# A change to a kernel

A Trainium2 kernel in raw Bass. Each change is traced through the code before it is run; then its result is given, and at the end why.

## The inputs

From the reference program:

~~~python
kernel_name = 'mk_conv_attn_hybrid_d2_conv_nchw512_r4_a742fb'
~~~

The reference program's inputs, by name, type and shape:

~~~text
x: float32 [4, 128, 16, 16]
L0_conv_gn_g: float32 [128]
L0_conv_gn_b: float32 [128]
L0_conv_pin_w: float32 [128, 128]
L0_conv_pin_b: float32 [128]
L0_conv_ln1_g: float32 [128]
L0_conv_ln1_b: float32 [128]
L0_conv_vproj_w: float32 [128, 128]
L0_conv_vproj_b: float32 [128]
L0_conv_mvp_w: float32 [128, 128]
L0_conv_mvp_b: float32 [128]
L0_conv_soff_w: float32 [128, 128]
L0_conv_soff_b: float32 [128]
L0_conv_attw_w: float32 [128, 64]
L0_conv_attw_b: float32 [64]
L0_conv_mop_w: float32 [128, 128]
L0_conv_mop_b: float32 [128]
L0_conv_dout_w: float32 [128, 128]
L0_conv_dout_b: float32 [128]
L0_conv_ln3_g: float32 [128]
L0_conv_ln3_b: float32 [128]
L0_conv_geglu_w: float32 [128, 1024]
L0_conv_geglu_b: float32 [1024]
L0_conv_dense_w: float32 [512, 128]
L0_conv_dense_b: float32 [128]
L0_conv_pout_w: float32 [128, 128]
L0_conv_pout_b: float32 [128]
L1_attn_wq: float32 [128, 128]
L1_attn_wk: float32 [128, 128]
L1_attn_wv: float32 [128, 128]
L1_attn_wproj: float32 [128, 128]
L1_ffn_gate_weight: float32 [16, 128]
L1_ffn_w1: float32 [16, 512, 128]
L1_ffn_w2: float32 [16, 128, 512]
~~~

## The kernel

This version passes the check below. Parts that the changes do not touch are left out, as marked.

~~~python
from contextlib import ExitStack
import concourse.bass as bass
from concourse import mybir
ALU = mybir.AluOpType
ACT = mybir.ActivationFunctionType
AX_X = mybir.AxisListType.X
F32 = mybir.dt.float32
BF16 = mybir.dt.bfloat16
F32R = mybir.dt.float32r
U32 = mybir.dt.uint32
I32 = mybir.dt.int32
P = 128
B, C, HW = 4, 128, 256
T = B * HW
TILES = T // P
HALF = T // 2
NH, DH, NP = 8, 16, 8
HP = NH * NP
GROUPS = 8
NK = 3
PARTS = 3
AH, AD = 8, 16
HROWS = 64
SPLIT = 3 * AD
PAIRS = AH // 2
E, TOPK, F = 16, 2, 512
FT = F // P
GE = 4
EPS = 1e-5
ROUND = 1.5 * 2 ** 23
def columns(**widths):
    at, where = 0, {}
    for name, n in widths.items():
        where[name] = (at, at + n)
        at += n
    return where, at
WAT, WTOTAL = columns(pin=C, vprojT=C, mvp=C, mopT=C, dout=C, soff=2 * HP, attw=HP,
                      geglu=2 * GE * P, denseT=GE * P, pout=C, wq=AH * HROWS, wk=AH * HROWS, wv=C, wproj=C, gate=E)
VAT, VTOTAL = columns(gn_g=1, gn_b=1, ln1_g=1, ln1_b=1, vproj_b=1, mop_b=1,
                      ln3_g=1, ln3_b=1, geglu_b=2 * GE, dense_b=1, pout_b=1)
RAT, RTOTAL = columns(mvp_b=C, soff_b=2 * HP, attw_b=HP, pin_b=C, dout_b=C)
def build(nc, x, weights, vectors, rows, w1_t, w2_t, out):
    with ExitStack() as ctx:
        def sb(name, shape, dt=F32):
            return ctx.enter_context(nc.sbuf_tensor(name, shape, dt))
        def sem(name):
            return ctx.enter_context(nc.semaphore(name))
        ps = ctx.enter_context(nc.psum_tensor("ps", [P, 8, 512], F32))
        ones_mean = sb("ones_mean", [P, P])
        ident = sb("ident", [P, P])
# ... lines 51 to 61 left out
        one_c = sb("one_c", [P, 1])
# ... lines 63 to 75 left out
        w1_h = sb("w1_h", [P, 2, F], F32R)
        w1_l = sb("w1_l", [P, 2, F], F32R)
        arena = sb("arena", [P, E * FT * P])
        w2_sb = arena[:, :].rearrange("f (n d) -> f n d", d=P)
        def W(name):
            a, b = WAT[name]
            return w_sb[:, a:b]
        def V(name, j=0):
            a, _ = VAT[name]
            return v_sb[:, a + j:a + j + 1]
        def R(name):
            a, b = RAT[name]
            return r_sb[:, a:b]
        def tok(name):
            return sb(name, [P, TILES, C])
# ... lines 91 to 97 left out
        t1_c = sb("t1_c", [P, T])
        hn = q_c
        gelu_g = sb("gelu_g", [P, 2, HALF])
        ff = sb("ff", [P, GE, T])
        x1_k = tok("x1_k")
        z1 = q_c
        o_c = xn
        x2_k = t1_k
        z2 = q_c
        x2_c = t1_c
# ... lines 108 to 128 left out
        proj = sb("proj", [P, TILES, 3 * HP])
# ... lines 130 to 154 left out
        qkp = [t[:, :, :].rearrange("c s (n t) -> c s n t", n=PAIRS) for t in (xm_h, xm_l)]
        v_k = sel[:, :, :, :].rearrange("k h p j -> k (h p j)").bitcast(F32)[:, 0:T].rearrange(
            "k (t c) -> k t c", c=C)
        v_wide = ff[:, :, :].rearrange("k a t -> k (a t)").rearrange("k (s t h c) -> k s t h c", s=2, t=2, h=AH)
        nmax = sb("nmax", [P, 2, AH])
        nmax_t = sb("nmax_t", [AH, 2, HW], F32R)
        prob_t = wk3[:, :, :, :].rearrange("q t n k -> q (t n k)")[:, 0:2 * 2 * HW].rearrange(
            "k (s c) -> k s c", s=2)
        o_raw = proj[:, :, :].rearrange("q t n -> q (t n)")[:, 0:2 * HW]
        inv_sum = sb("inv_sum", [P, 2, AH])
        o_tok = msda
        lg = sb("lg", [P, TILES, E])
# ... lines 167 to 175 left out
        gap = sb("gap", [P, TILES])
# ... lines 177 to 193 left out
        def sems(names):
            return [sem(n) for n in names.split()]
# ... lines 196 to 204 left out
        lns = {n: {k: sem(f"{n}_{k}") for k in ("var", "std", "rstd", "norm", "turned", "out")}
               for n in ("ln1", "ln3", "lna", "lnf")}
# ... lines 207 to 211 left out
        dist_mm, hot_ready, g_ready, g_free, prod_free = sems("dist_mm hot_ready g_ready g_free prod_free")
        msda_mm, msda_c_ready, out_mm, t1_ready, t1_mm, t1_c_ready = sems(
            "msda_mm msda_c_ready out_mm t1_ready t1_mm t1_c_ready")
        gate_mm, lin_mm, gelu_ready, ff_ready, x1_mm, x1_ready = sems(
            "gate_mm lin_mm gelu_ready ff_ready x1_mm x1_ready")
        qk_mm, high_ready, qk_ready, v_mm, v_ready, v_zeroed, v_placed = sems(
            "qk_mm high_ready qk_ready v_mm v_ready v_zeroed v_placed")
        sc_mm, nmax_ready, nt_mm, nmax_t_ready, st_mm, prob_ready, pv_mm = sems(
            "sc_mm nmax_ready nt_mm nmax_t_ready st_mm prob_ready pv_mm")
        o_raw_ready, turn_mm = sems("o_raw_ready turn_mm")
        inv_ready, o_ready, ot_mm, o_c_ready, ap_mm, x2_ready, x2_mm, x2_c_ready = sems(
            "inv_ready o_ready ot_mm o_c_ready ap_mm x2_ready x2_mm x2_c_ready")
        lg_mm, gap_ready, e2_ready, route_ready, rt_mm, route_t_ready, cnt_mm, cnt_read = sems(
# ... lines 225 to 227 left out
        hmean_ready, y_summed, y_rows_ready, y_mm, y_ready, moe_mm, y_out_ready = sems(
            "hmean_ready y_summed y_rows_ready y_mm y_ready moe_mm y_out_ready")
        def half(t, h):
            return t[:, h * HALF:(h + 1) * HALF]
        def four(t, h):
            return t[:, 4 * h:4 * h + 4, :].rearrange("k t c -> k (t c)")
        def rows4(t):
            return t.unsqueeze(1).to_broadcast([P, 4, P])
        def proj_ps(h):
            return ps[:, 4 * h:4 * h + 2, :].rearrange("k a (t n) -> k (a t) n", t=2)[:, :, 0:3 * HP]
        def val_ps(b):
            return ps[:, (6, 7, 2, 3)[b], 0:NK * C]
        def psum4(bank):
            return ps[:, bank, :].rearrange("k (t c) -> k t c", t=4)
        HOT_CREDIT, G_CREDIT, FREE_CREDIT, H_CREDIT, Y_CREDIT, O_CREDIT = 2, 3, 2, 2 * FT, 2, 1
        U_CREDIT = 5
        SLOTS = (6, 2, 4, 6, 2, 4, 2, 4)
        BACK = (5, 3, 3, 3, 3, 3, 2, 2)
        block = ctx.enter_context(nc.Block())
        @block.sync
        def _(sp):
            a, b1 = WAT["mvp"][1], WAT["attw"][1]
            for b in range(B):
                sp.dma_start(x_sb[:, b * HW:(b + 1) * HW], x[b]).then_inc(ld_x[b], 16)
            sp.dma_start(v_sb[:, :], vectors).then_inc(ld_v, 16)
            sp.dma_start(w_sb[:, 0:a], weights[:, 0:a]).then_inc(ld_wa, 16)
            sp.dma_start(r_sb[:, :], rows.to_broadcast([P, RTOTAL])).then_inc(ld_r, 16)
            sp.dma_start(w_sb[:, a:b1], weights[:, a:b1]).then_inc(ld_wb, 16)
            sp.dma_start(w_sb[:, b1:], weights[:, b1:]).then_inc(ld_wc, 16)
            for n in range(2):
                sp.dma_start(w1_sb[:, n, :], w1_t[n]).then_inc(ld_w1[n], 16)
            sp.wait_ge(g_ready, 4 * NH + G_CREDIT)
            sp.dma_start(w2_sb, w2_t).then_inc(ld_w2, 16)
            with sp.Fori(0, E // 2 - 1) as i:
                for n in range(2):
                    sp.wait_ge(w1_parted, 2 * i + n + 1)
                    sp.dma_start(w1_sb[:, n, :], w1_t[bass.ds(2 * i + 2 + n, 1)].rearrange("e d f -> (e d) f")).then_inc(
                        ld_w1[n], 16)
            for h in range(2):
                sp.wait_ge(y_out_ready, h + 1)
                sp.dma_start(out[2 * h:2 * h + 2].rearrange("b c l -> c b l"),
                             half(y_out, h).rearrange("c (b l) -> c b l", b=2)).then_inc(stored, 16)
            sp.wait_ge(stored, 32)
        @block.gpsimd
        def _(pool):
# ... lines 273 to 296 left out
            for k, (op, fill) in enumerate([(ALU.is_equal, 0.0), (ALU.not_equal, 1.0), (ALU.not_equal, 1.0)]):
                pool.wait_ge(sel_ready, k + 1)
                nc.gpsimd.affine_select(out=sel[:, :, :, :], in_=sel[:, :, :, :], compare_op=op, fill=fill, base=-NP * k,
                                        pattern=[[-32, 4], [-1, NP], [0, P]], channel_multiplier=1).then_inc(sel_ready, 1)
            def hat(out, at, k, spare, sided, ready):
                nc.gpsimd.tensor_scalar(out, at, 1.0 - k, 1.0, ALU.add, ALU.min)
                nc.gpsimd.tensor_scalar(spare, at, float(-k), 0.0, ALU.add, ALU.max).then_inc(sided, 1)
                pool.wait_ge(sided, 1)
                nc.gpsimd.tensor_tensor(out, out, spare, ALU.subtract).then_inc(ready, 1)
            spare = t1_k[:, :, 0:HP]
            pool.wait_ge(proj_ready, 4)
            hat(hat_x[:, :, :], proj[:, :, 0:HP], 0, spare, x_sided, hat_x_ready)
            pool.wait_ge(hat_x_ready, 1)
            pool.wait_ge(rest_ready, 1)
            hat(hat_y[:, 2, :, :], y_rest[:, :, :], 2, spare, y_sided, hat_y2_ready)
            pool.wait_ge(x1_mm, TILES)
            for slot in range(2):
                nc.gpsimd.memset(v_wide[:, slot, :, :, :], 0.0).then_inc(v_zeroed, 1)
                pool.wait_ge(v_zeroed, slot + 1)
                for i in range(4):
                    nc.gpsimd.memset(v_wide[:, slot, :, i::4, 32 * i + AD:32 * i + AD + 1], 1.0)
            def place_values(b, slot):
                for i in range(4):
                    ins = nc.gpsimd.tensor_tensor(
                        v_wide[:, slot, :, i::4, 32 * i:32 * i + AD],
                        v_k[:, bass.ds(2 * b, 2), :].rearrange("k t (h d) -> k t h d", h=AH)[:, :, i::4, :],
                        one_c[:, 0:1].unsqueeze(2).unsqueeze(3).to_broadcast([P, 2, 2, AD]), ALU.mult)
                ins.then_inc(v_placed, 1)
            pool.wait_ge(v_ready, 2)
            place_values(0, 0)
            place_values(1, 1)
            with pool.Fori(1, B // 2) as i:
                for n in range(2):
                    pool.wait_ge(pv_mm, 2 * AH * i + AH * n - AH + FREE_CREDIT)
                    place_values(2 * i + n, n)
            nc.gpsimd.memset(chosen_b[:, :, :], 0.0).then_inc(pool_step, 1)
            for h in range(2):
                pool.wait_ge(lns["lnf"]["out"], h + 1)
                nc.gpsimd.tensor_copy(half(z2_h, h).bitcast(F32R), half(z2, h)).then_inc(z2_parted, 1)
            for h in range(2):
                pool.wait_ge(z2_parted, h + 1)
                nc.gpsimd.tensor_tensor(half(z2_l, h), half(z2, h), half(z2_h, h), ALU.subtract).then_inc(z2_parted, 1)
            with pool.Fori(0, E // 2) as i:
                for n in range(2):
                    pool.wait_ge(ld_w1[n], 16 * i + 16)
                    pool.wait_ge(h_mm, 2 * FT * i + FT * n + FT)
                    nc.gpsimd.tensor_tensor(w1_h[:, n, :], w1_sb[:, n, :],
                                            one_c[:, 0:1].to_broadcast([P, F]), ALU.mult).then_inc(w1h_ready, 1)
# ... lines 345 to 347 left out
        CONSTS = 7
        VALUE_ORDER = (2, 3, 0, 1)
        @block.scalar
        def _(act):
            def ln_std_of(s, halves=(0, 1)):
                for h in halves:
                    act.wait_ge(s["var"], h + 1)
                    nc.scalar.activation(ln_std[:, 4 * h:4 * h + 4], ln_mv[:, 4 * h:4 * h + 4, 1], ACT.Sqrt,
                                         bias=eps_c[:, 0:1]).then_inc(s["std"], 1)
            def ln_out(s, bank, dst, gain=1.0, bias=0.0, halves=(0, 1)):
                for h in halves:
                    act.wait_ge(s["turned"], 4 * (h + 1))
                    nc.scalar.activation(half(dst, h), ps[:, bank + h, :], ACT.Identity,
                                         scale=gain, bias=bias).then_inc(s["out"], 1)
# ... lines 362 to 386 left out
            def value_rows(s, b):
                return s[:, b, :, :, :].rearrange("r h k d -> r k h d")
            def first_part(n, b):
                act.wait_ge(val_mm, n + 1)
                nc.scalar.activation(value_rows(val_p[0], b), val_ps(b).rearrange("r (k h d) -> r k h d", k=NK, h=NH),
                                     ACT.Copy).then_inc(val_p0, 1)
# ... lines 393 to 398 left out
            def one_hots(i, u, which=range(NP // 2)):
                act.wait_ge(g_ready, 4 * i + 2 * u + 1)
                for c in which:
                    act.wait_ge(dist_mm, 8 * i + 4 * u + c + 1)
                    nc.scalar.activation(hot[:, u, 2 * c:2 * c + 2, :, :],
                                         ps[:, 2 * (c % 2):2 * (c % 2) + 2, :].rearrange("r p (b q) -> r p b q", b=B),
                                         ACT.Relu, scale=-1.0, bias=one_less_sq[:, 0:1]).then_inc(hot_ready, 1)
# ... lines 406 to 419 left out
            def keep(src_bank, dst, normed, ready):
                for h in range(2):
                    act.wait_ge(normed, 4 * (h + 1))
                    nc.scalar.activation(four(dst, h), ps[:, src_bank + h, :], ACT.Copy).then_inc(ready, 1)
# ... lines 424 to 428 left out
            for n in range(2 * GE):
# ... lines 430 to 437 left out
                if n == 3:
                    for g in range(2):
                        act.wait_ge(t1_mm, 4 * (g + 1))
                        nc.scalar.activation(half(t1_c, g), ps[:, 4 + g, :], ACT.Copy).then_inc(t1_c_ready, 1)
            def high_parts(b, slot, n):
                act.wait_ge(qk_mm, 4 * b + n + 1)
                q_or_k, pairs = n % 2, slice(2 * (n // 2), 2 * (n // 2) + 2)
                nc.scalar.activation(qkp[q_or_k][:, slot, pairs, :],
                                     ps[:, 6 + n % 2, :].rearrange("c (n t) -> c n t", n=2), ACT.Identity,
                                     scale=high_by[:, q_or_k:q_or_k + 1]).then_inc(high_ready, 1)
            def exp_scores(b, h):
                act.wait_ge(st_mm, AH * b + h + 1)
                act.wait_ge(pv_mm, AH * b + h + 1)
                nc.scalar.activation(prob_t[:, h % 2, :], ps[:, 2 + h % 2, :], ACT.Exp).then_inc(prob_ready, 1)
            def attend(b, slot, last):
                for h in range(AH):
                    exp_scores(b, h)
                    if h in (0, 1) and not last:
                        for n in (2 * h, 2 * h + 1):
                            high_parts(b + 1, 1 - slot, n)
                act.wait_ge(pv_mm, AH * b + AH + FREE_CREDIT)
                nc.scalar.activation(o_raw, ps[:, 4, :], ACT.Copy).then_inc(o_raw_ready, 1)
            ln_std_of(lns["lna"], (0,))
            ln_out(lns["lna"], 4, z1, halves=(0,))
            act.wait_ge(dve_consts, 2)
# ... lines 463 to 468 left out
            for h in range(2):
                act.wait_ge(v_mm, 4 * (h + 1))
                nc.scalar.activation(v_k[:, 4 * h:4 * h + 4, :].rearrange("k t c -> k (t c)"), ps[:, 4 + h, :],
                                     ACT.Copy).then_inc(v_ready, 1)
            keep(2, x1_k, lns["lna"]["norm"], x1_ready)
            with act.Fori(0, B // 2 - 1) as i:
# ... lines 475 to 478 left out
            for h in range(2):
                act.wait_ge(ot_mm, 4 * (h + 1))
                nc.scalar.activation(half(o_c, h), ps[:, 4 + h, :], ACT.Copy).then_inc(o_c_ready, 1)
            ln_std_of(lns["lnf"])
            ln_out(lns["lnf"], 2, z2)
            keep(0, x2_k, lns["lnf"]["norm"], x2_ready)
            for h in range(2):
                act.wait_ge(x2_mm, 4 * (h + 1))
                nc.scalar.activation(half(x2_c, h), ps[:, 6 + h, :], ACT.Copy).then_inc(x2_c_ready, 1)
            act.wait_ge(gap_ready, 1)
            nc.scalar.activation(e2[:, :], gap[:, :], ACT.Exp).then_inc(e2_ready, 1)
            nc.scalar.activation(table_junk[:, :], eps_c[:, :], ACT.Silu)
            with act.Fori(0, E // 2) as i:
# ... lines 492 to 500 left out
        def _(dve):
            count = [0]
            def link(ins):
                count[0] += 1
                ins.then_inc(dve_step, 1)
                dve.wait_ge(dve_step, count[0])
            def ln_stats(s, src, h):
                for t in range(4 * h, 4 * h + 4):
                    ins = nc.vector.bn_stats(ln_st[:, t, :], src[:, t, :])
                link(ins)
                for t in range(4 * h, 4 * h + 4):
                    ins = nc.vector.bn_aggr(ln_mv[:, t, :], ln_st[:, t, :])
                ins.then_inc(s["var"], 1)
            def summed(bank):
                return ps[:, bank:bank + 2, :].rearrange("k a (t c) -> k (a t) c", c=C)
            def norm(s, bank, done):
                for h in range(2):
                    dve.wait_ge(done, 4 * (h + 1))
                    ln_stats(s, summed(bank), h)
                ln_apply(s, summed(bank))
            def ln_apply(s, src, halves=(0, 1)):
                for h in halves:
                    dve.wait_ge(s["std"], h + 1)
                    nc.vector.reciprocal(ln_rstd[:, 4 * h:4 * h + 4], ln_std[:, 4 * h:4 * h + 4]).then_inc(s["rstd"], 1)
                    dve.wait_ge(s["rstd"], h + 1)
                    dve.wait_ge(s["var"], h + 1)
                    for t in range(4 * h, 4 * h + 4):
                        nc.vector.tensor_scalar(nrm[:, t, :], src[:, t, :], ln_mv[:, t, 0:1], ln_rstd[:, t:t + 1],
                                                ALU.subtract, ALU.mult).then_inc(s["norm"], 1)
# ... lines 530 to 594 left out
            def by_head(t):
                return t[:, :, :].rearrange("q t (h p) -> q t h p", p=NP)
# ... lines 597 to 661 left out
            for n in range(2 * GE):
# ... lines 663 to 665 left out
                nc.vector.scalar_tensor_tensor(out=half(ff[:, j, :], h), in0=ps[:, 6 + n % 2, :],
                                               scalar=V("geglu_b", j), in1=gelu_g[:, n % 2, :],
                                               op0=ALU.add, op1=ALU.mult).then_inc(ff_ready, 1)
            dve.wait_ge(x1_mm, 4)
            ln_stats(lns["lna"], summed(2), 0)
            ln_apply(lns["lna"], summed(2), (0,))
            nc.vector.memset(gap[:, 4:5], 0.0).then_inc(prob_ready, FREE_CREDIT)
            nc.vector.memset(gap[:, 5:6], 0.0).then_inc(pv_mm, FREE_CREDIT)
            nc.vector.memset(gap[:, 6:7], 0.0).then_inc(o_raw_ready, O_CREDIT)
            nc.vector.memset(gap[:, 7:8], 0.0).then_inc(o_ready, O_CREDIT)
            def parts(b, slot, n):
                dve.wait_ge(high_ready, 4 * b + n + 1)
                q_or_k, pairs = n % 2, slice(2 * (n // 2), 2 * (n // 2) + 2)
                to = qkp[q_or_k][:, slot, pairs, :]
                nc.vector.scalar_tensor_tensor(out=to, in0=ps[:, 6 + n % 2, :].rearrange("c (n t) -> c n t", n=2),
                                               scalar=raw_by[:, q_or_k:q_or_k + 1], in1=to.bitcast(F32),
                                               op0=ALU.mult, op1=ALU.add).then_inc(qk_ready, 1)
            def row_max(b, h):
                dve.wait_ge(sc_mm, AH * b + h + 1)
                nc.vector.tensor_reduce(nmax[:, :, h], ps[:, h % 2, :].rearrange("q (t k) -> q t k", t=2),
                                        AX_X, ALU.max, negate=True).then_inc(nmax_ready, 1)
            def max_rows(b, slot):
                dve.wait_ge(nt_mm, b + 1)
                nc.vector.tensor_copy(nmax_t[:, slot, :], ps[0:AH, 0, 0:HW]).then_inc(nmax_t_ready, 1)
            def attend(b, slot, last):
                if not last:
                    for n in range(4):
                        parts(b + 1, 1 - slot, n)
                    for h in range(AH):
                        row_max(b + 1, h)
                    max_rows(b + 1, 1 - slot)
                dve.wait_ge(turn_mm, b + 1)
                o_ps = ps[:, 5, :].rearrange("q (t h c) -> q t h c", t=2, h=AH)
                nc.vector.reciprocal(inv_sum[:, :, :], o_ps[:, :, :, AD]).then_inc(inv_ready, 1)
                dve.wait_ge(inv_ready, b + 1)
                nc.vector.tensor_tensor(o_tok[:, bass.ds(2 * b, 2), :, :], o_ps[:, :, :, 0:AD],
                                        inv_sum[:, :, :].unsqueeze(3).to_broadcast([P, 2, AH, AD]),
                                        ALU.mult).then_inc(o_ready, 1)
            dve.wait_ge(x1_mm, 8)
            ln_stats(lns["lna"], summed(2), 1)
            dve.wait_ge(dve_consts, 2)
# ... lines 707 to 721 left out
            nc.vector.memset(lmax[:, 0:1], 0.0).then_inc(h_mm, H_CREDIT)
            nc.vector.memset(lmax[:, 1:2], 0.0).then_inc(h_used, U_CREDIT)
            nc.vector.memset(lmax[:, 2:3], 0.0).then_inc(y_mm, Y_CREDIT)
            norm(lns["lnf"], 0, ap_mm)
            dve.wait_ge(lg_mm, 1)
            link(nc.vector.tensor_copy(lg[:, :, :], ps[:, 4, 0:TILES * E].rearrange("t (n e) -> t n e", e=E)))
            for t in range(TILES):
                ins = nc.vector.max(top[:, t, :], lg[:, t, :])
            link(ins)
            nc.vector.tensor_tensor(gap[:, :], top[:, :, 1], top[:, :, 0], ALU.subtract).then_inc(gap_ready, 1)
            for t in range(TILES):
                ins = nc.vector.max_index(top_i[:, t, :], top[:, t, :], lg[:, t, :])
# ... lines 734 to 743 left out
            def masked(e, n):
                dve.wait_ge(h_mm, FT * e + FT)
                for h in range(2):
                    dve.wait_ge(mb_mm, 2 * e + h + 1)
                    mask = ps[:, 2 * h if isinstance(e, int) and e == 0 else 0, :]
                    nc.vector.tensor_tensor(half(xm_h[:, n, :], h), half(z2_h, h), mask, ALU.mult)
                    nc.vector.tensor_tensor(half(xm_l[:, n, :], h), half(z2_l, h), mask,
                                            ALU.mult).then_inc(xm_ready, 1)
# ... lines 752 to 765 left out
            def expert_pair(i, first, last):
                masked(2 * i + 1, 1)
                if not first:
                    means(2 * i - 1, 1)
                if not last:
                    masked(2 * i + 2, 0)
                means(2 * i, 0)
# ... lines 773 to 801 left out
        def _(pe):
            def turn(s, bank, halves=(0, 1)):
                for t in range(4 * halves[0], 4 * halves[-1] + 4):
                    pe.wait_ge(s["norm"], t + 1)
                    nc.tensor.transpose(ps[:, bank + t // 4, P * (t % 4):P * (t % 4) + P], nrm[:, t, :],
                                        ident[:, :]).then_inc(s["turned"], 1)
            def tile_of(bank, t):
                return ps[:, bank + t // 4, P * (t % 4):P * (t % 4) + P]
# ... lines 810 to 838 left out
            def proj_bias(h):
                for j in range(2):
                    nc.tensor.matmul(proj_ps(h)[:, 2 * j:2 * j + 2, :], ident[:, :], r_proj, start=True, stop=False,
                                     skip_group_check=True)
# ... lines 843 to 852 left out
            def values(b):
                o = val_ps(b).rearrange("r (k c) -> r k c", k=NK)
                nc.tensor.matmul(o[:, 0:2, :], ident[:, :], b_val.unsqueeze(1).to_broadcast([P, 2, P]),
                                 start=True, stop=False, skip_group_check=True)
                nc.tensor.matmul(o[:, 2, :], ident_less[:, :], b_val, start=False, stop=False, skip_group_check=True)
                for k in range(NK):
                    rows_k = P if k < 2 else P - 1
                    first = b * HW + k
                    ins = nc.tensor.matmul(o[0:rows_k, k, :], q_c[:, first:first + 2 * rows_k - 1:2], w_val,
                                           start=False, stop=True, skip_group_check=True)
                ins.then_inc(val_mm, 1)
# ... lines 864 to 879 left out
            def distances(i, u, c):
                pe.wait_ge(hot_ready, 8 * i + 4 * u + c + 1)
                for p in (2 * c, 2 * c + 1):
                    ins = nc.tensor.matmul(ps[:, 2 * (c % 2) + p % 2, :],
                                           sel[:, bass.ds(i % 4, 1), p, :].rearrange("k h j -> k (h j)"),
                                           terms_t[:, bass.ds(i // 4, 1), u * HALF:(u + 1) * HALF].rearrange(
                                               "k g q -> k (g q)"))
                ins.then_inc(dist_mm, 1)
            def gather(i, u, b):
                if b == 0:
                    pe.wait_ge(hot_ready, 8 * i + 4 * u + 4 + HOT_CREDIT)
                if b % 2 == 0:
                    pe.wait_ge(g_free, 4 * i + 2 * u + b // 2 + 1)
                for p in range(NP):
                    for s in range(PARTS):
                        rhs = val_p[s][:, b, bass.ds(i, 1), :, :].rearrange("r h k d -> r (h k d)")
                        ins = nc.tensor.matmul(ps[:, 4 + b, p * NK * DH:(p + 1) * NK * DH], hot[:, u, p, b, :], rhs,
                                               start=(s == 0), stop=(s == PARTS - 1))
                if b % 2:
                    ins.then_inc(g_ready, 1)
            def residual():
                for h in range(2):
                    nc.tensor.matmul(ps[:, 2 + h, :], ident[:, :], four(t0_k, h), start=True, stop=False,
                                     skip_group_check=True)
                for t in range(TILES):
                    nc.tensor.matmul(tile_of(2, t), q_c[:, t * P:(t + 1) * P], W("dout"), start=False, stop=False,
                                     skip_group_check=True)
            def sample(i, last):
                for c in range(NP // 2):
                    distances(i, 1, c)
                    gather(i, 0, c)
                for c in range(NP // 2):
                    if not last:
                        distances(i + 1, 0, c)
                    gather(i, 1, c)
# ... lines 915 to 934 left out
            def geglu_step(n):
                h, j = n // GE, n % GE
                pe.wait_ge(lns["ln3"]["out"], h + 1)
                if n >= 2:
                    pe.wait_ge(gelu_ready, n - 1)
                nc.tensor.matmul(ps[:, n % 2, :], geglu[:, (GE + j) * P:(GE + j + 1) * P], half(hn, h)).then_inc(gate_mm, 1)
                if n >= 2:
                    pe.wait_ge(ff_ready, n - 1)
                nc.tensor.matmul(ps[:, 6 + n % 2, :], geglu[:, j * P:(j + 1) * P], half(hn, h)).then_inc(lin_mm, 1)
            def feed_forward_out(t):
                cols = slice(t * P, (t + 1) * P)
                nc.tensor.matmul(tile_of(2, t), x_sb[:, cols], ident[:, :], start=True, stop=False)
                pe.wait_ge(t1_c_ready, t // 4 + 1)
                nc.tensor.matmul(tile_of(2, t), t1_c[:, cols], W("pout"), start=False, stop=False)
                pe.wait_ge(ff_ready, GE * (t // 4 + 1))
                for j in range(GE):
                    ins = nc.tensor.matmul(tile_of(2, t), ff[:, j, cols], w_dp[:, j, :], start=False, stop=(j == GE - 1))
                ins.then_inc(x1_mm, 1)
# ... lines 953 to 967 left out
            def project(b, n):
                if not (isinstance(b, int) and b == 0 and n < 2):
                    pe.wait_ge(qk_ready, 4 * b + n - 1)
                w = W(("wq", "wk")[n % 2])
                for j in range(2):
                    at_w = (2 * (n // 2) + j) * P
                    ins = nc.tensor.matmul(ps[:, 6 + n % 2, j * HW:(j + 1) * HW], w[:, at_w:at_w + P],
                                           z1[:, bass.ds(b * HW, HW)])
                ins.then_inc(qk_mm, 1)
            def head(slot, q_or_k, h):
                r = HROWS * (h % 2)
                return qkp[q_or_k][r:r + SPLIT, slot, h // 2, :]
            def scores(b, slot, h):
                if h in (0, AH // 2):
                    pe.wait_ge(qk_ready, 4 * b + (4 if h else 2))
                if h == 0 and not (isinstance(b, int) and b == 0):
                    pe.wait_ge(nmax_t_ready, b)
                if h >= 2:
                    pe.wait_ge(nmax_ready, AH * b + h - 1)
                for t in range(2):
                    ins = nc.tensor.matmul(ps[:, h % 2, t * HW:(t + 1) * HW], head(slot, 0, h)[:, t * P:(t + 1) * P],
                                           head(slot, 1, h))
                ins.then_inc(sc_mm, 1)
            def turn_max(b):
                pe.wait_ge(nmax_ready, AH * b + AH)
                for t in range(2):
                    ins = nc.tensor.transpose(ps[0:AH, 0, t * P:(t + 1) * P], nmax[:, t, :], ident[:, :])
                ins.then_inc(nt_mm, 1)
            def scores_t(b, slot, h):
                if h == 0:
                    pe.wait_ge(nmax_t_ready, b + 1)
                pe.wait_ge(prob_ready, AH * b + h + 1)
                for t in range(2):
                    o = ps[:, 2 + h % 2, t * HW:(t + 1) * HW]
                    nc.tensor.matmul(o, pick[:, h:h + 1].to_broadcast([AH, P]), nmax_t[:, slot, :], start=True, stop=False)
                    ins = nc.tensor.matmul(o, head(slot, 1, h)[:, t * P:(t + 1) * P], head(slot, 0, h), start=False, stop=True)
                ins.then_inc(st_mm, 1)
            def weigh_values(b, slot, h):
                pe.wait_ge(prob_ready, AH * b + h + 1 + FREE_CREDIT)
                if h == 0:
                    pe.wait_ge(v_placed, b + 1)
                    pe.wait_ge(o_raw_ready, b + O_CREDIT)
                for t in range(2):
                    ins = nc.tensor.matmul(ps[:, 4, (h // 4) * HW:(h // 4 + 1) * HW], v_wide[:, slot, t, h, :],
                                           prob_t[:, h % 2, t * HW:(t + 1) * HW],
                                           start=(h % 4 == 0 and t == 0), stop=(h % 4 == 3 and t == 1))
                ins.then_inc(pv_mm, 1)
            def turn_out(b):
                pe.wait_ge(o_raw_ready, b + 1 + O_CREDIT)
                pe.wait_ge(o_ready, b + O_CREDIT)
                for t in range(2):
                    for g in range(2):
                        at_t = (2 * t + g) * P
                        ins = nc.tensor.transpose(ps[:, 5, at_t:at_t + P],
                                                  o_raw[:, g * HW + t * P:g * HW + (t + 1) * P], ident[:, :])
                ins.then_inc(turn_mm, 1)
            def attend(b, slot, last):
                for h in range(AH):
                    if not last:
                        if h < 2:
                            project(b + 1, 2 * h)
                            project(b + 1, 2 * h + 1)
                        elif h < 6:
                            scores(b + 1, 1 - slot, 2 * h - 4)
                            scores(b + 1, 1 - slot, 2 * h - 3)
                        elif h == 6:
                            turn_max(b + 1)
                    weigh_values(b, slot, h)
                    if h + 2 < AH:
                        scores_t(b, slot, h + 2)
                    elif not last:
                        scores_t(b + 1, 1 - slot, h + 2 - AH)
                turn_out(b)
# ... lines 1041 to 1056 left out
            turn_max(0)
            pe.wait_ge(v_ready, 2)
            pe.wait_ge(x1_ready, 2)
            scores_t(0, 0, 0)
# ... lines 1061 to 1064 left out
            attend(B - 2, 0, False)
            attend(B - 1, 1, True)
            for h in range(2):
                nc.tensor.matmul(ps[:, h, :], ident[:, :], four(x1_k, h), start=True, stop=False, skip_group_check=True)
            pe.wait_ge(o_ready, B + O_CREDIT)
            for t in range(TILES):
                nc.tensor.transpose(tile_of(4, t), o_tok[:, t, :, :].rearrange("q h d -> q (h d)"),
                                    ident[:, :]).then_inc(ot_mm, 1)
            for t in range(TILES):
                pe.wait_ge(o_c_ready, t // 4 + 1)
                nc.tensor.matmul(tile_of(0, t), o_c[:, t * P:(t + 1) * P], W("wproj"), start=False, stop=True,
                                 skip_group_check=True).then_inc(ap_mm, 1)
            turn(lns["lnf"], 2)
            for t in range(TILES):
                pe.wait_ge(lns["lnf"]["out"], t // 4 + 1)
                ins = nc.tensor.matmul(ps[:, 4, t * E:(t + 1) * E], z2[:, t * P:(t + 1) * P], W("gate"))
            ins.then_inc(lg_mm, 1)
            for t in range(TILES):
                pe.wait_ge(x2_ready, t // 4 + 1)
                nc.tensor.transpose(tile_of(6, t), x2_k[:, t, :], ident[:, :]).then_inc(x2_mm, 1)
            pe.wait_ge(route_ready, 1)
            pe.wait_ge(pool_step, 5)
            for t in range(TILES):
                nc.tensor.transpose(ps[:, 5, 64 * t:64 * t + 64].bitcast(BF16), chosen_b[:, t, :],
                                    ident_b[:, :]).then_inc(rt_mm, 1)
            def choose(e, h):
                first = isinstance(e, int) and e == 0
                if not first:
                    pe.wait_ge(xm_ready, 2 * e + h)
                nc.tensor.matmul(ps[:, 2 * h if first else 0, :], ident_b[:, bass.ds(e, 1)].to_broadcast([P, P]),
                                 half(chosen_t, h)).then_inc(mb_mm, 1)
            def hidden(e, n, following):
                if following:
                    choose(e + 1, 0)
                pe.wait_ge(w1_parted, e + 1)
                for f in range(FT):
                    at_slot = FT * n + f
                    pe.wait_ge(h_used, FT * e + f + 1 - BACK[at_slot] + U_CREDIT)
                    cols = slice(f * P, (f + 1) * P)
                    for h in range(2):
                        if f == 0:
                            pe.wait_ge(xm_ready, 2 * e + h + 1)
                        o = ps[:, SLOTS[at_slot] + h, :]
                        nc.tensor.matmul(o, w1_h[:, n, cols], half(xm_h[:, n, :], h), start=True, stop=False)
                        nc.tensor.matmul(o, w1_h[:, n, cols], half(xm_l[:, n, :], h), start=False, stop=False)
                        ins = nc.tensor.matmul(o, w1_l[:, n, cols], half(xm_h[:, n, :], h), start=False, stop=True)
                    ins.then_inc(h_mm, 1)
                    if following and f == 1:
                        choose(e + 1, 1)
                    if not following and f == 2:
                        pe.wait_ge(route_ready, 2)
                        for t in range(TILES):
                            nc.tensor.transpose(ps[0:E, 6 + t // 4, P * (t % 4):P * (t % 4) + P], route[:, t, :],
                                                ident[:, :]).then_inc(rt_mm, 1)
            def mean_out(e, n):
                pe.wait_ge(y_rows_ready, e + 1)
                nc.tensor.matmul(ps[0:E, 1, 0:P], own_col[:, n, :], y_rows[:, n, :], start=False, stop=False,
                                 skip_group_check=True).then_inc(y_mm, 1)
            def expert_pair(i, first, last):
                hidden(2 * i, 0, True)
                if not first:
                    mean_out(2 * i - 2, 0)
                hidden(2 * i + 1, 1, not last)
                if not first:
                    mean_out(2 * i - 1, 1)
            pe.wait_ge(x2_ready, 2)
            for t in range(TILES):
                ins = nc.tensor.matmul(ps[:, 1, 2 * P:2 * P + E], ones_b[:, :], chosen_b[:, t, 0:E], start=(t == 0),
                                       stop=(t == TILES - 1))
# ... lines 1134 to 1138 left out
            nc.tensor.matmul(ps[0:E, 1, 0:P], zero_c[:, :], ident[:, :], start=True, stop=False, skip_group_check=True)
            pe.wait_ge(x2_c_ready, 2)
            expert_pair(0, True, False)
            with pe.Fori(1, E // 2 - 1) as i:
# ... lines 1143 to 1151 left out
def kernel(**inputs):
# ... lines 1153 to 1156 left out
    def L(n):
        return a["L0_conv_" + n]
    def thrice(w):
        heads = w.T.reshape(C, AH, AD)
        return np.concatenate([heads] * 3 + [np.zeros_like(heads)], axis=2).reshape(C, AH * HROWS)
# ... lines 1162 to 1179 left out
    for name, v in arrays.items():
        v = np.ascontiguousarray(v)
        feeds[f"in_{name}"] = v
        args.append(nc.dram_tensor(f"in_{name}", v.shape, F32, kind="ExternalInput").ap())
    out = nc.dram_tensor("out", (B, C, HW), F32, kind="ExternalOutput").ap()
# ... lines 1185 to 1188 left out
~~~

## The check

Each version is built for the chip and then run in the instruction-level simulator with its race detector on. The run must end, and the outputs must be finite and agree with the reference within bounds. A version can fail by a data race, a semaphore race, a deadlock, NaN or inf, wrong values, a read of memory that it has not written, or a refusal by the build. The simulator fills memory that was never written with NaN and refuses most reads of bytes that still belong to an earlier tile. The race detector takes semaphore waits and drains, with what follows from them, as order. Queue order serves between TensorE's matmuls and transposes, except in the row-tile case below; on another engine it does not order a compute instruction's write after an earlier compute instruction's read, whatever the distance. It also counts as data races, when nothing orders them, two engines on one PSUM bank and 32-partition quadrant, reads included; two matmuls from different row tiles of one tiling mode into one bank and quadrant; and two Pool instructions in which different Q7 cores both read or both write the same 16 partitions, the cores being counted from each operand's start partition. A wait on an engine's compute instruction covers its earlier compute instructions. Most reads of SBUF or PSUM bytes last written under another tensor's name are refused, padding included.

## Change 1, to the kernel above

~~~diff
--- before.py
+++ after.py
@@ -98,7 +98,7 @@
         t1_c = sb("t1_c", [P, T])
         hn = q_c
         gelu_g = sb("gelu_g", [P, 2, HALF])
-        ff = sb("ff", [P, GE, T])
+        ff = arena[:, 0:GE * T].rearrange("c (j t) -> c j t", j=GE)
         x1_k = tok("x1_k")
         z1 = q_c
         o_c = xn
@@ -155,12 +155,14 @@
         qkp = [t[:, :, :].rearrange("c s (n t) -> c s n t", n=PAIRS) for t in (xm_h, xm_l)]
         v_k = sel[:, :, :, :].rearrange("k h p j -> k (h p j)").bitcast(F32)[:, 0:T].rearrange(
             "k (t c) -> k t c", c=C)
-        v_wide = ff[:, :, :].rearrange("k a t -> k (a t)").rearrange("k (s t h c) -> k s t h c", s=2, t=2, h=AH)
+        v_wide = sb("v_wide", [P, 2, 2, AH, P], F32R)
         nmax = sb("nmax", [P, 2, AH])
         nmax_t = sb("nmax_t", [AH, 2, HW], F32R)
         prob_t = wk3[:, :, :, :].rearrange("q t n k -> q (t n k)")[:, 0:2 * 2 * HW].rearrange(
             "k (s c) -> k s c", s=2)
-        o_raw = proj[:, :, :].rearrange("q t n -> q (t n)")[:, 0:2 * HW]
+        prob_h, prob_l = w1_h, w1_l
+        o_raw = proj[:, :, :].rearrange("q t n -> q (t n)")[:, 0:PAIRS * HW]
+        o_sum = sb("o_sum", [P, 2, AH, AD])
         inv_sum = sb("inv_sum", [P, 2, AH])
         o_tok = msda
         lg = sb("lg", [P, TILES, E])
@@ -214,11 +216,11 @@
             "msda_mm msda_c_ready out_mm t1_ready t1_mm t1_c_ready")
         gate_mm, lin_mm, gelu_ready, ff_ready, x1_mm, x1_ready = sems(
             "gate_mm lin_mm gelu_ready ff_ready x1_mm x1_ready")
-        qk_mm, high_ready, qk_ready, v_mm, v_ready, v_zeroed, v_placed = sems(
-            "qk_mm high_ready qk_ready v_mm v_ready v_zeroed v_placed")
-        sc_mm, nmax_ready, nt_mm, nmax_t_ready, st_mm, prob_ready, pv_mm = sems(
-            "sc_mm nmax_ready nt_mm nmax_t_ready st_mm prob_ready pv_mm")
-        o_raw_ready, turn_mm = sems("o_raw_ready turn_mm")
+        qk_mm, high_ready, qk_ready, v_mm, v_ready, v_zeroed, v_high, v_placed = sems(
+            "qk_mm high_ready qk_ready v_mm v_ready v_zeroed v_high v_placed")
+        sc_mm, nmax_ready, nt_mm, nmax_t_ready, st_mm, prob_ready, prob_l_ready, pv_mm = sems(
+            "sc_mm nmax_ready nt_mm nmax_t_ready st_mm prob_ready prob_l_ready pv_mm")
+        o_raw_ready, turn_mm, o_added = sems("o_raw_ready turn_mm o_added")
         inv_ready, o_ready, ot_mm, o_c_ready, ap_mm, x2_ready, x2_mm, x2_c_ready = sems(
             "inv_ready o_ready ot_mm o_c_ready ap_mm x2_ready x2_mm x2_c_ready")
         lg_mm, gap_ready, e2_ready, route_ready, rt_mm, route_t_ready, cnt_mm, cnt_read = sems(
@@ -256,7 +258,7 @@
             sp.dma_start(w_sb[:, b1:], weights[:, b1:]).then_inc(ld_wc, 16)
             for n in range(2):
                 sp.dma_start(w1_sb[:, n, :], w1_t[n]).then_inc(ld_w1[n], 16)
-            sp.wait_ge(g_ready, 4 * NH + G_CREDIT)
+            sp.wait_ge(x1_mm, TILES)
             sp.dma_start(w2_sb, w2_t).then_inc(ld_w2, 16)
             with sp.Fori(0, E // 2 - 1) as i:
                 for n in range(2):
@@ -309,26 +311,42 @@
             pool.wait_ge(hat_x_ready, 1)
             pool.wait_ge(rest_ready, 1)
             hat(hat_y[:, 2, :, :], y_rest[:, :, :], 2, spare, y_sided, hat_y2_ready)
-            pool.wait_ge(x1_mm, TILES)
             for slot in range(2):
-                nc.gpsimd.memset(v_wide[:, slot, :, :, :], 0.0).then_inc(v_zeroed, 1)
+                nc.gpsimd.memset(v_wide[:, slot, :, :, :].bitcast(F32), 0.0).then_inc(v_zeroed, 1)
                 pool.wait_ge(v_zeroed, slot + 1)
-                for i in range(4):
-                    nc.gpsimd.memset(v_wide[:, slot, :, i::4, 32 * i + AD:32 * i + AD + 1], 1.0)
+                for u in range(2):
+                    at_one = HROWS * u + AD
+                    nc.gpsimd.memset(v_wide[:, slot, :, u::2, at_one:at_one + 1].bitcast(F32), 1.0)
             def place_values(b, slot):
-                for i in range(4):
-                    ins = nc.gpsimd.tensor_tensor(
-                        v_wide[:, slot, :, i::4, 32 * i:32 * i + AD],
-                        v_k[:, bass.ds(2 * b, 2), :].rearrange("k t (h d) -> k t h d", h=AH)[:, :, i::4, :],
-                        one_c[:, 0:1].unsqueeze(2).unsqueeze(3).to_broadcast([P, 2, 2, AD]), ALU.mult)
+                def of_heads(u):
+                    return v_k[:, bass.ds(2 * b, 2), :].rearrange("k t (h d) -> k t h d", h=AH)[:, :, u::2, :]
+                for u in range(2):
+                    high = v_wide[:, slot, :, u::2, HROWS * u:HROWS * u + AD]
+                    nc.gpsimd.tensor_tensor(high, of_heads(u),
+                                            one_c[:, 0:1].unsqueeze(2).unsqueeze(3).to_broadcast([P, 2, PAIRS, AD]),
+                                            ALU.mult).then_inc(v_high, 1)
+                pool.wait_ge(v_high, 2 * b + 2)
+                for u in range(2):
+                    high = v_wide[:, slot, :, u::2, HROWS * u:HROWS * u + AD]
+                    at_low = HROWS * u + 2 * AD
+                    ins = nc.gpsimd.tensor_tensor(v_wide[:, slot, :, u::2, at_low:at_low + AD], of_heads(u),
+                                                  high.bitcast(F32), ALU.subtract)
                 ins.then_inc(v_placed, 1)
+            def low_probs(b):
+                for h in range(AH):
+                    pool.wait_ge(prob_ready, AH * b + h + 1 + FREE_CREDIT)
+                    nc.gpsimd.tensor_tensor(prob_l[:, h % 2, :], prob_t[:, h % 2, :], prob_h[:, h % 2, :].bitcast(F32),
+                                            ALU.subtract).then_inc(prob_l_ready, 1)
             pool.wait_ge(v_ready, 2)
             place_values(0, 0)
             place_values(1, 1)
-            with pool.Fori(1, B // 2) as i:
+            with pool.Fori(0, B // 2 - 1) as i:
                 for n in range(2):
-                    pool.wait_ge(pv_mm, 2 * AH * i + AH * n - AH + FREE_CREDIT)
-                    place_values(2 * i + n, n)
+                    low_probs(2 * i + n)
+                    pool.wait_ge(pv_mm, 2 * AH * i + AH * n + AH + FREE_CREDIT)
+                    place_values(2 * i + 2 + n, n)
+            low_probs(B - 2)
+            low_probs(B - 1)
             nc.gpsimd.memset(chosen_b[:, :, :], 0.0).then_inc(pool_step, 1)
             for h in range(2):
                 pool.wait_ge(lns["lnf"]["out"], h + 1)
@@ -448,15 +466,20 @@
             def exp_scores(b, h):
                 act.wait_ge(st_mm, AH * b + h + 1)
                 act.wait_ge(pv_mm, AH * b + h + 1)
+                nc.scalar.activation(prob_h[:, h % 2, :], ps[:, 2 + h % 2, :], ACT.Exp)
                 nc.scalar.activation(prob_t[:, h % 2, :], ps[:, 2 + h % 2, :], ACT.Exp).then_inc(prob_ready, 1)
+            def outputs(b, n):
+                act.wait_ge(pv_mm, AH * b + (n + 1) * AH // 2 + FREE_CREDIT)
+                nc.scalar.activation(o_raw[:, n * HALF:(n + 1) * HALF], ps[:, 4 + n, :], ACT.Copy).then_inc(o_raw_ready, 1)
             def attend(b, slot, last):
                 for h in range(AH):
                     exp_scores(b, h)
                     if h in (0, 1) and not last:
                         for n in (2 * h, 2 * h + 1):
                             high_parts(b + 1, 1 - slot, n)
-                act.wait_ge(pv_mm, AH * b + AH + FREE_CREDIT)
-                nc.scalar.activation(o_raw, ps[:, 4, :], ACT.Copy).then_inc(o_raw_ready, 1)
+                    if h == AH // 2 + 1:
+                        outputs(b, 0)
+                outputs(b, 1)
             ln_std_of(lns["lna"], (0,))
             ln_out(lns["lna"], 4, z1, halves=(0,))
             act.wait_ge(dve_consts, 2)
@@ -481,10 +504,10 @@
                 nc.scalar.activation(half(o_c, h), ps[:, 4 + h, :], ACT.Copy).then_inc(o_c_ready, 1)
             ln_std_of(lns["lnf"])
             ln_out(lns["lnf"], 2, z2)
-            keep(0, x2_k, lns["lnf"]["norm"], x2_ready)
+            keep(6, x2_k, lns["lnf"]["norm"], x2_ready)
             for h in range(2):
                 act.wait_ge(x2_mm, 4 * (h + 1))
-                nc.scalar.activation(half(x2_c, h), ps[:, 6 + h, :], ACT.Copy).then_inc(x2_c_ready, 1)
+                nc.scalar.activation(half(x2_c, h), ps[:, h, :], ACT.Copy).then_inc(x2_c_ready, 1)
             act.wait_ge(gap_ready, 1)
             nc.scalar.activation(e2[:, :], gap[:, :], ACT.Exp).then_inc(e2_ready, 1)
             nc.scalar.activation(table_junk[:, :], eps_c[:, :], ACT.Silu)
@@ -671,7 +694,6 @@
             ln_apply(lns["lna"], summed(2), (0,))
             nc.vector.memset(gap[:, 4:5], 0.0).then_inc(prob_ready, FREE_CREDIT)
             nc.vector.memset(gap[:, 5:6], 0.0).then_inc(pv_mm, FREE_CREDIT)
-            nc.vector.memset(gap[:, 6:7], 0.0).then_inc(o_raw_ready, O_CREDIT)
             nc.vector.memset(gap[:, 7:8], 0.0).then_inc(o_ready, O_CREDIT)
             def parts(b, slot, n):
                 dve.wait_ge(high_ready, 4 * b + n + 1)
@@ -695,10 +717,14 @@
                         row_max(b + 1, h)
                     max_rows(b + 1, 1 - slot)
                 dve.wait_ge(turn_mm, b + 1)
-                o_ps = ps[:, 5, :].rearrange("q (t h c) -> q t h c", t=2, h=AH)
-                nc.vector.reciprocal(inv_sum[:, :, :], o_ps[:, :, :, AD]).then_inc(inv_ready, 1)
+                o_ps = ps[:, 0:2, :].rearrange("q t (h c) -> q t h c", h=AH)
+                nc.vector.reciprocal(inv_sum[:, :, :], o_ps[:, :, :, AD])
+                nc.vector.tensor_copy(o_sum[:, :, :, :], o_ps[:, :, :, 0:AD]).then_inc(inv_ready, 1)
                 dve.wait_ge(inv_ready, b + 1)
-                nc.vector.tensor_tensor(o_tok[:, bass.ds(2 * b, 2), :, :], o_ps[:, :, :, 0:AD],
+                nc.vector.tensor_tensor(o_sum[:, :, :, :], o_sum[:, :, :, :], o_ps[:, :, :, 2 * AD:3 * AD],
+                                        ALU.add).then_inc(o_added, 1)
+                dve.wait_ge(o_added, b + 1)
+                nc.vector.tensor_tensor(o_tok[:, bass.ds(2 * b, 2), :, :], o_sum[:, :, :, :],
                                         inv_sum[:, :, :].unsqueeze(3).to_broadcast([P, 2, AH, AD]),
                                         ALU.mult).then_inc(o_ready, 1)
             dve.wait_ge(x1_mm, 8)
@@ -722,7 +748,7 @@
             nc.vector.memset(lmax[:, 0:1], 0.0).then_inc(h_mm, H_CREDIT)
             nc.vector.memset(lmax[:, 1:2], 0.0).then_inc(h_used, U_CREDIT)
             nc.vector.memset(lmax[:, 2:3], 0.0).then_inc(y_mm, Y_CREDIT)
-            norm(lns["lnf"], 0, ap_mm)
+            norm(lns["lnf"], 6, ap_mm)
             dve.wait_ge(lg_mm, 1)
             link(nc.vector.tensor_copy(lg[:, :, :], ps[:, 4, 0:TILES * E].rearrange("t (n e) -> t n e", e=E)))
             for t in range(TILES):
@@ -982,6 +1008,7 @@
                     pe.wait_ge(qk_ready, 4 * b + (4 if h else 2))
                 if h == 0 and not (isinstance(b, int) and b == 0):
                     pe.wait_ge(nmax_t_ready, b)
+                    pe.wait_ge(o_ready, b - 1 + O_CREDIT)
                 if h >= 2:
                     pe.wait_ge(nmax_ready, AH * b + h - 1)
                 for t in range(2):
@@ -1003,23 +1030,23 @@
                     ins = nc.tensor.matmul(o, head(slot, 1, h)[:, t * P:(t + 1) * P], head(slot, 0, h), start=False, stop=True)
                 ins.then_inc(st_mm, 1)
             def weigh_values(b, slot, h):
-                pe.wait_ge(prob_ready, AH * b + h + 1 + FREE_CREDIT)
                 if h == 0:
                     pe.wait_ge(v_placed, b + 1)
-                    pe.wait_ge(o_raw_ready, b + O_CREDIT)
-                for t in range(2):
-                    ins = nc.tensor.matmul(ps[:, 4, (h // 4) * HW:(h // 4 + 1) * HW], v_wide[:, slot, t, h, :],
-                                           prob_t[:, h % 2, t * HW:(t + 1) * HW],
-                                           start=(h % 4 == 0 and t == 0), stop=(h % 4 == 3 and t == 1))
+                o = ps[:, 4 + h // 4, (h // 2 % 2) * HW:(h // 2 % 2 + 1) * HW]
+                for part, ready, credit in ((prob_h, prob_ready, FREE_CREDIT), (prob_l, prob_l_ready, 0)):
+                    pe.wait_ge(ready, AH * b + h + 1 + credit)
+                    for t in range(2):
+                        ins = nc.tensor.matmul(o, v_wide[:, slot, t, h, :], part[:, h % 2, t * HW:(t + 1) * HW],
+                                               start=(h % 2 == 0 and t == 0 and part is prob_h),
+                                               stop=(h % 2 == 1 and t == 1 and part is prob_l))
                 ins.then_inc(pv_mm, 1)
             def turn_out(b):
-                pe.wait_ge(o_raw_ready, b + 1 + O_CREDIT)
+                pe.wait_ge(o_raw_ready, 2 * b + 2)
                 pe.wait_ge(o_ready, b + O_CREDIT)
                 for t in range(2):
-                    for g in range(2):
-                        at_t = (2 * t + g) * P
-                        ins = nc.tensor.transpose(ps[:, 5, at_t:at_t + P],
-                                                  o_raw[:, g * HW + t * P:g * HW + (t + 1) * P], ident[:, :])
+                    for n in range(PAIRS):
+                        ins = nc.tensor.transpose(ps[:, t, n * P:(n + 1) * P],
+                                                  o_raw[:, n * HW + t * P:n * HW + (t + 1) * P], ident[:, :])
                 ins.then_inc(turn_mm, 1)
             def attend(b, slot, last):
                 for h in range(AH):
@@ -1065,14 +1092,14 @@
             attend(B - 2, 0, False)
             attend(B - 1, 1, True)
             for h in range(2):
-                nc.tensor.matmul(ps[:, h, :], ident[:, :], four(x1_k, h), start=True, stop=False, skip_group_check=True)
+                nc.tensor.matmul(ps[:, 6 + h, :], ident[:, :], four(x1_k, h), start=True, stop=False, skip_group_check=True)
             pe.wait_ge(o_ready, B + O_CREDIT)
             for t in range(TILES):
                 nc.tensor.transpose(tile_of(4, t), o_tok[:, t, :, :].rearrange("q h d -> q (h d)"),
                                     ident[:, :]).then_inc(ot_mm, 1)
             for t in range(TILES):
                 pe.wait_ge(o_c_ready, t // 4 + 1)
-                nc.tensor.matmul(tile_of(0, t), o_c[:, t * P:(t + 1) * P], W("wproj"), start=False, stop=True,
+                nc.tensor.matmul(tile_of(6, t), o_c[:, t * P:(t + 1) * P], W("wproj"), start=False, stop=True,
                                  skip_group_check=True).then_inc(ap_mm, 1)
             turn(lns["lnf"], 2)
             for t in range(TILES):
@@ -1081,7 +1108,7 @@
             ins.then_inc(lg_mm, 1)
             for t in range(TILES):
                 pe.wait_ge(x2_ready, t // 4 + 1)
-                nc.tensor.transpose(tile_of(6, t), x2_k[:, t, :], ident[:, :]).then_inc(x2_mm, 1)
+                nc.tensor.transpose(tile_of(0, t), x2_k[:, t, :], ident[:, :]).then_inc(x2_mm, 1)
             pe.wait_ge(route_ready, 1)
             pe.wait_ge(pool_step, 5)
             for t in range(TILES):
@@ -1127,7 +1154,7 @@
                 hidden(2 * i + 1, 1, not last)
                 if not first:
                     mean_out(2 * i - 1, 1)
-            pe.wait_ge(x2_ready, 2)
+            pe.wait_ge(x2_c_ready, 2)
             for t in range(TILES):
                 ins = nc.tensor.matmul(ps[:, 1, 2 * P:2 * P + E], ones_b[:, :], chosen_b[:, t, 0:E], start=(t == 0),
                                        stop=(t == TILES - 1))
~~~

### Trace

1. Hunks in order, no judgement.
 - `ff` moves from its own tensor to `arena[:, 0:4096]`.
 - `v_wide` becomes its own F32R tensor; `prob_h, prob_l = w1_h, w1_l`; `o_raw` grows to 1024 columns of `proj`; `o_sum` is new.
 - Semaphores `v_high`, `prob_l_ready`, `o_added` are new.
 - The w2 load waits `x1_mm` instead of `g_ready`.
 - Pool: the `x1_mm` wait goes, the placement of ones and values changes, `low_probs` is new, and the Fori is re-indexed.
 - ACT: a second Exp; `outputs` copies banks 4 and 5; `keep` reads 6/7; x2_c comes from 0/1.
 - DVE: the `o_raw_ready` credit goes; `o_ps` moves to banks 0:2 with a high + low add; the lnf norm is on 6.
 - PE: an added `o_ready` wait in `scores`; new `weigh_values` and `turn_out`; residual and projection in 6/7; x2 transposes in 0/1; the count waits `x2_c_ready`.

2. Space. `ff` gave up 4*1024*4 = 16384 bytes; `v_wide` takes 2*2*8*128*4 = 16384. `o_sum` adds 2*8*16*4 = 1024. Growth is 1 KiB; the total cannot be formed from the print.

3. `ff` in `arena`. Arena has 16*4*128 = 8192 columns and `ff` takes 4096. Could an older arena view still be live when DVE writes `ff`? The old program let the w2 DMA overwrite all of arena after `g_ready >= 4*NH + G_CREDIT`, so its older contents are dead after the last gather. DVE writes `ff` from bank `6 + n % 2`, the result of `lin_mm` matmuls that PE issues after the gathers, and TensorE finishes matmuls in order. The DVE wait itself lies in left-out lines 663 to 665. On the far side, the DMA waits `x1_mm >= 8`, and the eighth increment is on the last matmul reading `ff`. Other aliases of `ff` in left-out lines cannot be seen.

4. `v_wide` contents. Zero memset, wait `v_zeroed`, ones at 64u+16, high at 64u..64u+15, low at 64u+32..64u+47. Shapes are [P,2,4,16] on all sides, the broadcast included. Every column is written before PE reads, since PE waits `v_placed`, whose instruction follows the memsets. `v_high` counts: b=0 waits 2, b=1 waits 4, b=2 waits 6, b=3 waits 8, with two increments per call. The removed `x1_mm` wait guarded the shared `ff` bytes only; `v_k` is still guarded by `v_ready >= 2`.

5. Slot reuse. The Fori runs i=0 only: `low_probs(0)`, wait pv_mm >= 10 (8 real + 2), `place_values(2, 0)`; then `low_probs(1)`, wait 18, `place_values(3, 1)`. Those waits cover PE's reads of the slot, and through `v_placed` the Pool's own earlier read of the high part. Then `low_probs(2)` and `low_probs(3)`. PE at batch 2 waits `v_placed >= 3`, which needs only batch 0 finished. No cycle.

6. Probability buffers. At head h ACT waits pv_mm >= 8b+h+1, which is 8b+h-1 real, so head h-2 is consumed. Does that also cover the Pool's reads of `prob_t` and `prob_h`? PE's pv_mm matmul for h-2 followed its `prob_l_ready` wait, so it does. The Pool's write of `prob_l` at h follows prob_ready >= 8b+h+3, which ACT posts after head h-2 was consumed. For h=0 and 1 the credits of 2 suffice. Can ACT's increments stand in for DVE's prob_ready credit? ACT's first exp waits pv_mm >= 1, whose credit DVE gives after the prob_ready one, so no.
   Later `w1_h` writes by the Pool come after `lnf` out, hence after all PV matmuls.

7. PV arithmetic. Head h goes to bank 4+h//4, offset (h//2%2)*256. Heads 0 and 1 share a group with start at h=0; head 2 starts again in bank 4. The start clears the bank's bits but not data (Trainium skill, "PSUM — Partial Sum Buffer"), and pair 0 is finished, so its sums stay. `o_raw` column is (h//2)*256, 1024 of 1536 in `proj`. The transpose lands head 2n+u at n*128+u*64 of bank t, matching `(h c)` with c=64. High + low at 0:16 and 32:48 divided by the sum at 16 is right. `prob_h + prob_l` restores the fp32 exponential nearly exactly, so the F32R split costs little.

8. Removed wait `o_raw_ready, b + O_CREDIT` in `weigh_values`. Can PE overwrite bank 4 while ACT copies batch b-1? PE first waits prob_ready >= 8b+3, reached only by ACT's exp of (b,0), which comes after both `outputs(b-1, ·)`. A wait on that instruction covers ACT's earlier ones. For b=0, banks 4/5 were last read for `v_k`, and PE waits `v_ready >= 2` first.
   `outputs(b, 0)` after h=5 waits 8b+6: heads 0..3 done. PE issues st(5) after weighing head 3, so ACT does not block itself. PE is then on bank 5. `o_raw` overwriting follows pv_mm of batch b, after `turn_out(b-1)` in PE order.
   With the credit gone, `turn_out` waits 2b+2: 2, 4, 6, 8, two increments per batch.

9. Banks 0/1. `turn_out(b)` follows `scores_t(b+1, ·, 0)`, which waited nmax_t_ready >= b+2, so all of DVE's `row_max` and `max_rows` reads are over. For the last batch `o_ready >= 4` covers batch 2. In `attend(1)`, `scores(2, ·, 0)` waits o_ready >= 2: one real plus credit, so batch 0's reads of 0/1 are finished; `scores(3)` in `attend(2)` waits 3, batch 1 likewise. DVE posts it before starting on the next batch's parts, so no loop of waits appears.

10. DVE tail. Reciprocal, copy, wait inv_ready, in-place add with one PSUM input, wait o_added, multiply. Next batch's write of `inv_sum` and `o_sum` against the previous multiply's read: DVE waits turn_mm, and `turn_out(b+1)` waited o_ready >= b+2, real b+1. Ordered.

11. Later banks. Residual into 6/7: the last `scores` wait qk_ready 4b+4 closes ACT and DVE reads there. x2 transposes into 0/1 follow o_ready >= 5. The count in bank 1 now waits x2_c_ready 2, the ACT copies of 0/1. Expert slot 0 in 6/7 comes after that wait, which follows `keep` on ACT, itself after DVE's norm. Lines 1134 to 1138, probably the first `choose`, are left out but follow the wait.

12. Legality. The Pool touches only SBUF. The F32R operands of PV are written as F32R except zeros and ones memset through `.bitcast(F32)`; both values are exact in any rounding. Whether the builder objects to such a producer is not stated by the Trainium skill.

13. Weighing. No printed line gives a fault. The riskiest access is PE's overwrite of banks 4/5 without the old wait, closed by `pe.wait_ge(ready, AH * b + h + 1 + credit)` on `prob_ready`. What remains is the memset bitcast, the unseen aliases of `ff`, and 1 KiB of space. The forecast is a pass.

Verdict before the run: it passes the check (chance of passing: 80 in 100).

### Result

The version passed the check.

## Why change 1 passed

A near version failed with a data race:

~~~text
PsumBankConflict: PSUM bank conflict (core 0): PE WRITE(ps) and the earlier DVE READ(ps) both use PSUM bank 0, partitions 0-31, and nothing orders them: the earlier instruction is DVE instruction #289 and engine PE is only synchronized with DVE instructions through #286.
Prior Instruction I-1264 : DVE TensorTensor wait:S[inv_ready]>=3 out=[dt.float32@o_sum_set:[[256, 128], [1, 256]]] in=[dt.float32@o_sum_set:[[256, 128], [1, 256]], dt.float32@ps_set+32:[[4096, 128], [64, 16], [1, 16]]] op=AluOpType.add  update:S[o_added]++1
[cut]
~~~

From that version to this one:

~~~diff
--- before.py
+++ after.py
@@ -1043,4 +1043,5 @@
             def turn_out(b):
                 pe.wait_ge(o_raw_ready, 2 * b + 2)
+                pe.wait_ge(o_ready, b + O_CREDIT)
                 for t in range(2):
                     for n in range(PAIRS):
~~~

The easiest place to break is the turn of the last batch's outputs. The change moves `turn_out` to `ps[:, t, n * P:(n + 1) * P]`, banks 0 and 1, where DVE now reads `o_ps` three times per batch: the reciprocal, the copy and the add. The wait added in `scores`, `pe.wait_ge(o_ready, b - 1 + O_CREDIT)`, protects batches 1 and 2: before `turn_out(1)` it demands 2, before `turn_out(2)` it demands 3. In `attend(B - 1, 1, True)` no `scores` call runs, so for `turn_out(3)` only its own `pe.wait_ge(o_ready, b + O_CREDIT)` remains. It demands 4, one credit and three real increments, so the multiply of batch 2 and every DVE instruction before it are complete.

The near version lacks exactly that line. Its message names a DVE add with `wait:S[inv_ready]>=3`, which is batch 2, reading the low parts at `ps_set+32`, against a PE write of bank 0. The PE instruction is not printed; it is likely the first transpose of `turn_out(3)`. PE was synchronized through DVE #286, likely the copy in `max_rows(3, ...)`, while the add is #289.

The rule comes from the check's statement and the message: two engines on one PSUM bank and 32-partition quadrant need an order, reads included. The Trainium skill's PSUM page makes such an overlap a hardware error. The chip was not run.

The trace in hindsight. The forecast was right. Step 9 decided it with "For the last batch `o_ready >= 4` covers batch 2": 3 + 1 = 4, three real increments. It also told this apart from the waits of 2 and 3 in `scores`. Step 13 ranked banks 4/5 as riskiest; the near run shows banks 0/1 were at least as exposed. The pass settles, for the build and simulator, the doubt of step 12 on memsets through `.bitcast(F32)`, the space left open in step 2, and the unseen aliases of `ff` in step 3. Step 3 rested partly on left-out waits, and step 11 guessed at left-out lines before the experts. Who later writes `prob_l`'s bytes, `w1_l`, was not traced; those lines are left out.

To carry over. When a PSUM result moves into banks that another stage uses, check the last loop trip separately: waits that come with next-batch work, such as those in `scores`, vanish there, and unless a remaining wait covers the previous batch's readers, the writer needs its own wait for them.
